# A change to a kernel

A Trainium2 kernel in raw Bass. Each change is traced through the code before it is run; then its result is given, and at the end why.

## The reference

~~~python
import numpy as np
import jax
import jax.numpy as jnp
def _softmax(x, axis=-1):
    return jax.nn.softmax(x, axis=axis)
def _gelu(x):
    return jax.nn.gelu(x, approximate=True)
def _silu(x):
    return jax.nn.silu(x)
def _sigmoid(x):
    return jax.nn.sigmoid(x)
def _layernorm(x, axis=-1, eps=1e-05):
    m = jnp.mean(x, axis=axis, keepdims=True)
    v = jnp.var(x, axis=axis, keepdims=True)
    return (x - m) / jnp.sqrt(v + eps)
def _scatter_add(tgt, idx, src, axis=0):
    return tgt.at[idx].add(src)
def _segment_sum(src, seg, n):
    return jax.ops.segment_sum(src, seg, n)
kernel_name = 'mk_sandwich_d1_jaxref_r4_3dfba7'
def setup_inputs(seed: int=0):
    np.random.seed(seed)
    _w = jnp.asarray
    def _L0_attn_setup():
        import jax, jax.numpy as jnp
        import numpy as np
        import math
        EMBED_DIM = 512
        NUM_HEADS = 16
        HEAD_DIM = EMBED_DIM // NUM_HEADS
        SCALE = 1.0 / math.sqrt(HEAD_DIM)
        _BASE = 2.0 ** (-2.0 ** (-(math.log2(NUM_HEADS) - 3)))
        ALIBI_SLOPES = np.array([_BASE ** i for i in range(1, NUM_HEADS + 1)], dtype=np.float32)
        key = jax.random.key(seed)
        ks = jax.random.split(key, 7)
        B, L, D, R_KV, R_Q = (2, 512, EMBED_DIM, 128, 384)
        std = 0.02
        return {'hidden_states': jax.random.normal(ks[0], (B, L, D), jnp.float32), 'Wq_down': jax.random.normal(ks[1], (R_Q, D), jnp.float32) * std, 'Wq_up': jax.random.normal(ks[2], (NUM_HEADS * HEAD_DIM, R_Q), jnp.float32) * std, 'Wkv_down': jax.random.normal(ks[3], (R_KV, D), jnp.float32) * std, 'k_up': jax.random.normal(ks[4], (NUM_HEADS, R_KV, HEAD_DIM), jnp.float32) * std, 'v_up': jax.random.normal(ks[5], (NUM_HEADS, R_KV, HEAD_DIM), jnp.float32) * std, 'Wo': jax.random.normal(ks[6], (D, D), jnp.float32) * std}
    _L0_attn_in = _L0_attn_setup()
    def _L0_ffn_setup():
        import jax, jax.numpy as jnp
        import numpy as np
        _FP4_LUT = jnp.array([0.0, 0.5, 1.0, 1.5, 2.0, 3.0, 4.0, 6.0, -0.0, -0.5, -1.0, -1.5, -2.0, -3.0, -4.0, -6.0], dtype=jnp.float32)
        GROUP_SIZE = 128
        EPS = 1e-06
        def _dequant_fp4(packed_i32, scales_f16, group_size):
            out_f, in_p = packed_i32.shape
            w = packed_i32.astype(jnp.uint32)
            shifts = jnp.arange(8, dtype=jnp.uint32) * 4
            nib = w[:, :, None] >> shifts & jnp.uint32(15)
            vals = _FP4_LUT[nib.astype(jnp.int32)].reshape(out_f, in_p * 8)
            s = scales_f16.astype(jnp.float32).T
            s_full = jnp.repeat(s, group_size, axis=1)
            return vals * s_full
        key = jax.random.key(seed)
        k1, k2, k3, k4, k5 = jax.random.split(key, 5)
        B, S, H, I = (4, 512, 512, 1408)
        x = jax.random.normal(k1, (B, S, H), dtype=jnp.float32)
        gate_up_packed = jax.random.randint(k2, (2 * I, H // 8), 0, 2147483647, dtype=jnp.int32)
        gate_up_scales = jax.random.uniform(k3, (H // GROUP_SIZE, 2 * I), dtype=jnp.float32).astype(jnp.float16)
        down_packed = jax.random.randint(k4, (H, I // 8), 0, 2147483647, dtype=jnp.int32)
        down_scales = jax.random.uniform(k5, (I // GROUP_SIZE, H), dtype=jnp.float32).astype(jnp.float16)
        return {'x': x, 'gate_up_packed': gate_up_packed, 'gate_up_scales': gate_up_scales, 'down_packed': down_packed, 'down_scales': down_scales}
    _L0_ffn_in = _L0_ffn_setup()
    _d = {'L0_attn_hidden_states': _L0_attn_in['hidden_states'], 'L0_attn_Wq_down': _L0_attn_in['Wq_down'], 'L0_attn_Wq_up': _L0_attn_in['Wq_up'], 'L0_attn_Wkv_down': _L0_attn_in['Wkv_down'], 'L0_attn_k_up': _L0_attn_in['k_up'], 'L0_attn_v_up': _L0_attn_in['v_up'], 'L0_attn_Wo': _L0_attn_in['Wo'], 'L0_ffn_gate_up_packed': _L0_ffn_in['gate_up_packed'], 'L0_ffn_gate_up_scales': _L0_ffn_in['gate_up_scales'], 'L0_ffn_down_packed': _L0_ffn_in['down_packed'], 'L0_ffn_down_scales': _L0_ffn_in['down_scales']}
    _x0 = _d['L0_attn_hidden_states']
    _d['L0_attn_hidden_states'] = jax.random.normal(jax.random.fold_in(jax.random.key(seed), 1), (16, 512, 512), dtype=_x0.dtype)
    del _x0
    return _d
def reference(L0_attn_hidden_states, L0_attn_Wq_down, L0_attn_Wq_up, L0_attn_Wkv_down, L0_attn_k_up, L0_attn_v_up, L0_attn_Wo, L0_ffn_gate_up_packed, L0_ffn_gate_up_scales, L0_ffn_down_packed, L0_ffn_down_scales):
    def _L0_attn_ref(hidden_states, Wq_down, Wq_up, Wkv_down, k_up, v_up, Wo):
        import jax, jax.numpy as jnp
        import numpy as np
        import math
        EMBED_DIM = 512
        NUM_HEADS = 16
        HEAD_DIM = EMBED_DIM // NUM_HEADS
        SCALE = 1.0 / math.sqrt(HEAD_DIM)
        _BASE = 2.0 ** (-2.0 ** (-(math.log2(NUM_HEADS) - 3)))
        ALIBI_SLOPES = np.array([_BASE ** i for i in range(1, NUM_HEADS + 1)], dtype=np.float32)
        B, L, D = hidden_states.shape
        q = hidden_states @ Wq_down.T @ Wq_up.T
        q = q.reshape(B, L, NUM_HEADS, HEAD_DIM).transpose(0, 2, 1, 3)
        c = hidden_states @ Wkv_down.T
        k = jnp.einsum('bsr,hrd->bhsd', c, k_up)
        v = jnp.einsum('bsr,hrd->bhsd', c, v_up)
        scores = jnp.einsum('bhqd,bhkd->bhqk', q, k) * SCALE
        pos = jnp.arange(L)
        dist = jnp.abs(pos[:, None] - pos[None, :]).astype(jnp.float32)
        slopes = jnp.asarray(ALIBI_SLOPES)
        scores = scores - slopes[None, :, None, None] * dist[None, None, :, :]
        causal = pos[:, None] >= pos[None, :]
        scores = jnp.where(causal[None, None], scores, -jnp.inf)
        attn = jax.nn.softmax(scores.astype(jnp.float32), axis=-1).astype(scores.dtype)
        out = jnp.einsum('bhqk,bhkd->bhqd', attn, v)
        out = out.transpose(0, 2, 1, 3).reshape(B, L, D)
        return out @ Wo.T
    def _L0_ffn_ref(x, gate_up_packed, gate_up_scales, down_packed, down_scales):
        import jax, jax.numpy as jnp
        import numpy as np
        _FP4_LUT = jnp.array([0.0, 0.5, 1.0, 1.5, 2.0, 3.0, 4.0, 6.0, -0.0, -0.5, -1.0, -1.5, -2.0, -3.0, -4.0, -6.0], dtype=jnp.float32)
        GROUP_SIZE = 128
        EPS = 1e-06
        def _dequant_fp4(packed_i32, scales_f16, group_size):
            out_f, in_p = packed_i32.shape
            w = packed_i32.astype(jnp.uint32)
            shifts = jnp.arange(8, dtype=jnp.uint32) * 4
            nib = w[:, :, None] >> shifts & jnp.uint32(15)
            vals = _FP4_LUT[nib.astype(jnp.int32)].reshape(out_f, in_p * 8)
            s = scales_f16.astype(jnp.float32).T
            s_full = jnp.repeat(s, group_size, axis=1)
            return vals * s_full
        I = gate_up_packed.shape[0] // 2
        w_gu = _dequant_fp4(gate_up_packed, gate_up_scales, GROUP_SIZE)
        w_down = _dequant_fp4(down_packed, down_scales, GROUP_SIZE)
        gate_up = jnp.einsum('bsh,oh->bso', x, w_gu)
        gate, up = (gate_up[..., :I], gate_up[..., I:])
        h = jax.nn.silu(gate) * up
        y = jnp.einsum('bsi,hi->bsh', h, w_down)
        rms = jnp.sqrt(jnp.mean(y * y, axis=-1, keepdims=True) + EPS)
        return y / rms
    x = L0_attn_hidden_states
    x = x + _layernorm(_L0_attn_ref(_layernorm(x, axis=-1), L0_attn_Wq_down, L0_attn_Wq_up, L0_attn_Wkv_down, L0_attn_k_up, L0_attn_v_up, L0_attn_Wo), axis=-1)
    x = x + _layernorm(_L0_ffn_ref(_layernorm(x, axis=-1), L0_ffn_gate_up_packed, L0_ffn_gate_up_scales, L0_ffn_down_packed, L0_ffn_down_scales), axis=-1)
    return x
_drawn_inputs = setup_inputs
def setup_inputs(seed=0):
    import zlib
    import numpy as np
    out = dict(_drawn_inputs(seed))
    spreads = {}
    factors = {'L0_attn_Wq_down': 4.225, 'L0_attn_Wq_up': 4.171, 'L0_attn_k_up': 4.197}
    for name, (base, spread) in spreads.items():
        noise = np.random.default_rng([zlib.crc32(name.encode()), seed]).standard_normal(out[name].shape)
        drawn = base * np.exp(spread * noise) if base else spread * noise
        out[name] = jnp.asarray(drawn.astype(out[name].dtype))
    for name, factor in factors.items():
        out[name] = (out[name] * factor).astype(out[name].dtype)
    return out
~~~

## The kernel

This version passes the check below. Parts that the changes do not touch are left out, as marked.

~~~python
from contextlib import ExitStack
import concourse.bass as bass
import numpy as np
from concourse import mybir
B, L, D = 16, 512, 512
H, HD = 16, 32
RQ, RKV = 384, 128
I = 1408
P = 128
NT = L // P
KC = D // P
HG = P // HD
NG = H // HG
MI = I // P
GROUPS = D // P
UNITS = 2 * MI + MI
S_X, S_W, S_WQ, S_W4 = 2.0 ** 4, 2.0 ** 8, 2.0 ** 6, 2.0 ** 6
S_C, S_QK, S_V, S_H = 2.0 ** 4, 2.0 ** 4, 2.0 ** 6, 2.0 ** -8
S_SCORE = S_QK * S_QK
ROW_MAX = 1024.0
FP8_SCALE = 2.0 ** 6
EPS, RMS_EPS = 1e-5, 1e-6
COUNTS = {
    "dense": (0, 13, 43, 43), "freev": (0, 9, 31, 31), "freea": (0, 4, 12, 12), "spare": (0, 4, 8, 8),
    "sparefree": (0, 4, 8, 8), "hi": (0, 13, 17, 17),
    "mx": (0, 64, 64, 64), "low": (0, 64, 64, 64), "rowsum": (0, 64, 64, 64), "ln": (0, 2, 2, 2), "mh": (0, 2, 2, 2),
    "mt": (0, 2, 2, 2), "mrowc": (0, 2, 2, 2), "mrow": (0, 96, 96, 96),
    "st": (0, 64, 64, 64), "exp": (0, 64, 64, 64), "pv": (0, 16, 16, 16),
    "oh": (0, 4, 4, 4), "ol": (0, 4, 4, 4), "kstk": (0, 192, 192, 192), "qstk0": (0, 192, 192, 192), "qstk1": (0, 192, 192, 192), "xin": (16, 16, 16, 0),
    "xres": (64, 0, 64, 64), "ln1": (4, 4, 4, 0), "ve": (1, 1, 7, 6), "rs": (1, 1, 7, 6),
    "z2": (0, 0, 4, 4), "add2": (0, 0, 4, 4), "ln3": (0, 0, 4, 4), "yn": (0, 0, 4, 4),
    "po": (0, 0, 4, 4), "out0": (16, 0, 32, 32), "out1": (16, 0, 32, 32), "tanh": (0, 0, 11, 11), "hh": (0, 0, 11, 11),
    "hl": (0, 0, 11, 11), "chain": (8, 16, 48, 40),
}
ATT_JOBS = {"C": 0, "Q": 1, "K": 3, "Q1": 7, "V": 9}
BOTH_JOBS = {"WO": 0, "C": 4, "Q": 5, "K": 7, "Q1": 11, "V": 13, "F": 17, "D": 17 + 2 * MI}
FFN_JOBS = {"WO": 0, "F": 4, "D": 4 + 2 * MI}
TAKES = {"WO": "a", "C": "v", "Q": "v", "K": "v", "Q1": "v", "V": "a", "F": "v", "D": "a"}
HALF = H * NT // 2
AHEAD = 46
SLOTS = ([((2 * s, 2 * s + 1), ()) for s in range(AHEAD // 2)] +
         [((AHEAD + s,), (s,)) for s in range(H * NT - AHEAD)] +
         [((), (H * NT - AHEAD + 2 * s, H * NT - AHEAD + 2 * s + 1)) for s in range(AHEAD // 2)])
NS = len(SLOTS)
LN_SPLIT, LN_ROWS, LN_COPY = (18, 42), (19, 43), (20, 44)
LN1_SLOT = 45
BEHIND = 2
THREE = 18
X_STAGES = 2
V_FIRST = 2
GU_PRODUCTS = 3 * KC
D_PRODUCTS = 3 * MI
D_FIRST = 18
F_FIRST = 30
D_TAIL = 12
PER_SLOT = [8] * (AHEAD // 2) + [5] * (H * NT - AHEAD) + [3.5] * (AHEAD // 2)
LN_AT = (16, 40)
PER_SLOT[17], PER_SLOT[18], PER_SLOT[41] = 11, 10, 11
UP_PRODUCTS = 2 * MI * GU_PRODUCTS
ALL_PRODUCTS = UP_PRODUCTS + NT * D_PRODUCTS
def cut(slot):
    todo = ALL_PRODUCTS - D_TAIL - F_FIRST
    return F_FIRST + int(todo * sum(PER_SLOT[:slot]) / sum(PER_SLOT) + 0.5)
def done(products):
    return next((s for s in range(NS) if cut(s + 1) >= products), NS) if products > F_FIRST else -2
def up_done(m, up):
    return done(GU_PRODUCTS * (2 * m + up + 1))
def down_done(i):
    return done(UP_PRODUCTS + (D_PRODUCTS + D_FIRST, 2 * D_PRODUCTS, 3 * D_PRODUCTS, 4 * D_PRODUCTS)[i])
def layer_program(nc, x, wq_down, wq_up_t, wkv_down_t, k_up_t, v_up_t, wo_t, gu_packed, gu_scales,
                  dn_packed, dn_scales, aug_q, aug_k, tri, eye32, eye16, eye_big, out):
    f32, f16, bf16 = mybir.dt.float32, mybir.dt.float16, mybir.dt.bfloat16
    i32, fp8 = mybir.dt.int32, mybir.dt.float8e4
    ACT, ALU = mybir.ActivationFunctionType, mybir.AluOpType
    ctx = ExitStack()
    with ctx:
        def sb(name, shape, dt):
            return ctx.enter_context(nc.sbuf_tensor(name, shape, dt))
# ... lines 79 to 90 left out
        qst = sb("qst", [P, H, L], f16)
        kst = sb("kst", [P, H, L], f16)
# ... lines 93 to 106 left out
        GUW, DNW = 2 * MI * (D // 8), KC * (I // 8)
        W = GUW + DNW
# ... lines 109 to 117 left out
        raw_wqu = qf[:, 3 * D:6 * D].rearrange("p (a b) -> p a b", a=3)
        raw_kup = qf[:, 6 * D:7 * D]
        raw_vup = qf[:, 7 * D:8 * D]
        raw_wkv = kf[:, 0:D].rearrange("p (a b) -> p a b", a=KC)
        raw_wo = kf[:, D:5 * D].rearrange("p (a b) -> p a b", a=KC)
        SC0, NSC = 5 * W + 4 * D, 2 * MI * GROUPS + KC * MI
        sc16 = arena[:, SC0:SC0 + NSC // 2].bitcast(f16)
        sc32 = arena[:, SC0 + NSC // 2:SC0 + NSC // 2 + NSC]
        mmax = sb("mmax", [P, L], bf16)
        tri_sb = sb("tri_sb", [P, P], f16)
        id32 = sb("id32", [P, P], f32)
        id16 = sb("id16", [P, P], f16)
        idbig = sb("idbig", [P, P], f16)
        ones = sb("ones", [P, HD], f32)
        ncol = sb("ncol", [P, H * NT], f32)
        scol = sb("scol", [P, H * NT], f32)
        lcol = sb("lcol", [P, H * NT], f32)
        mh = sb("mh", [P, 2, 3 * HALF], f16)
        mrow = sb("mrow", [3 * HALF, 2, P], f16)
        half = sb("half", [P, NT], f32)
        st6 = {n: sb("st6_" + n, [P, NT, 6], f32) for n in ("ln1", "ln2", "ln3", "lo")}
        mv = {n: sb("mv_" + n, [P, NT, 2], f32) for n in ("ln1", "ln2", "ln3", "lo")}
        ve = {n: sb("ve_" + n, [P, NT], f32) for n in ("ln1", "ln2", "ln3", "lo")}
        rs = {n: sb("rs_" + n, [P, NT], f32) for n in ("ln1", "ln2", "ln3", "lo")}
        def ps(name):
            return ctx.enter_context(nc.psum_tensor(name, [P, 512], f32))
# ... lines 144 to 149 left out
        probs = (prob, xin, x2t.rearrange("p s a b -> p (s a b)").bitcast(f32).rearrange("p (a b) -> p a b", a=HG))
        def prob_of(s):
            return probs[0 if s % 2 == 0 else 1 if s < X_STAGES else 2]
        def st_bank(e):
            return score[e % 2] if e < THREE else (score + low_bank[1:])[e % 3]
        def mx_bank(k):
            return spare[k % 4] if k < AHEAD else low_bank[k % 2]
        sem = {n: ctx.enter_context(nc.semaphore("s_" + n)) for n in COUNTS}
        s_w = ctx.enter_context(nc.semaphore("s_w"))
        s_w4 = ctx.enter_context(nc.semaphore("s_w4"))
        s_const = ctx.enter_context(nc.semaphore("s_const"))
        s_aug = ctx.enter_context(nc.semaphore("s_aug"))
        s_passed_v = ctx.enter_context(nc.semaphore("s_passed_v"))
        s_passed_t = ctx.enter_context(nc.semaphore("s_passed_t"))
        s_mask = ctx.enter_context(nc.semaphore("s_mask"))
        s_ones = ctx.enter_context(nc.semaphore("s_ones"))
        s_half = ctx.enter_context(nc.semaphore("s_half"))
        s_bits = ctx.enter_context(nc.semaphore("s_bits"))
        s_prep_mm = ctx.enter_context(nc.semaphore("s_prep_mm"))
        s_prep_hi = ctx.enter_context(nc.semaphore("s_prep_hi"))
        s_prep_lo = ctx.enter_context(nc.semaphore("s_prep_lo"))
        s_raw_hi = ctx.enter_context(nc.semaphore("s_raw_hi"))
        s_raw_lo = ctx.enter_context(nc.semaphore("s_raw_lo"))
        s_blk_a = ctx.enter_context(nc.semaphore("s_blk_a"))
        s_blk_v = ctx.enter_context(nc.semaphore("s_blk_v"))
        def val(name, t, k):
            pre, n0, nb, n_last = COUNTS[name]
            if isinstance(t, int) and t == 0:
                return pre + k
            if isinstance(t, int) and t == B:
                return pre + n0 + nb * (B - 2) + n_last + k
            return nb * t + (pre + n0 - nb + k)
        def jobs(t):
            if isinstance(t, int) and t == 0:
                return ATT_JOBS
            return FFN_JOBS if isinstance(t, int) and t == B else BOTH_JOBS
        def job_f(t, m, up):
            return jobs(t)["F"] + 2 * m + up
        def job_q(t, g):
            return jobs(t)["Q"] + g if g < 2 else jobs(t)["Q1"] + g - 2
# ... lines 190 to 212 left out
        def unit_dst(u, s):
            if u < 2 * MI:
                return wgu[:, s, :, P * u:P * u + P]
            return wdn[:, s, u - 2 * MI, :].rearrange("p (a b) -> p a b", a=4)
        block = ctx.enter_context(nc.Block())
        @block.tensor
        def _(pe):
            def open_job(t, n):
# ... lines 221 to 227 left out
                elif not (isinstance(t, int) and t == 0):
                    if n == 3:
                        pe.wait_ge(sem["ol"], val("ol", t, 0))
                    else:
                        taken(pe, t, n - 3)
            def products(dst, tt, first=True, last=True):
                for k, (w, a) in enumerate(tt):
                    ins = nc.tensor.matmul(dst, w, a, start=first and k == 0, stop=last and k == len(tt) - 1)
                return ins
            def transposes(c, src):
                for i in range(NT):
                    ins = nc.tensor.transpose(spare[c][:, P * i:P * i + P], src(i), id32[:, :])
                ins.then_inc(sem["spare"], 1)
            def prepare():
                pe.wait_ge(s_const, 64)
                pe.wait_ge(s_ones, 1)
                pe.wait_ge(s_w, 96)
                for c in range(KC):
                    for r in range(3):
                        ins = nc.tensor.matmul(wide_dense[c][:, :], raw_wqd[:, r, P * c:P * c + P], raw_wqu[:, r, :],
                                               start=r == 0, stop=r == 2)
                    ins.then_inc(s_prep_mm, 1)
                for u in range(UNITS):
                    pe.wait_ge(s_prep_lo, u + 1)
                    pe.wait_ge(s_blk_v if u % 2 else s_blk_a, 4 * (u // 2) + 4)
                    for g in range(4):
                        ins = nc.tensor.transpose(wide_dense[u % 4][:, P * g:P * g + P], wblk[:, u % 4, g, :], id32[:, :])
                    ins.then_inc(s_prep_mm, 1)
                pe.wait_ge(s_prep_lo, KC + UNITS)
                pe.wait_ge(s_raw_lo, 4)
            def step(t, att, ffn, nxt):
                j = jobs(t)
                if att:
                    pe.wait_ge(sem["ln1"], val("ln1", t, 0) if not (isinstance(t, int) and t == 0) else 4)
                    for c in range(KC):
                        transposes(c, lambda i: xin[:, i, P * c:P * c + P])
                if ffn:
                    for part, (lo, hi) in enumerate(((0, 3 * (NG - 1)), (3 * (NG - 1), 3 * NG))):
                        pe.wait_ge(sem["ol"], val("ol", t, part - 1))
                        for i in range(NT):
# ... lines 268 to 272 left out
                            if part == 1:
                                ins.then_inc(sem["dense"], 1)
                if att:
                    pe.wait_ge(sem["sparefree"], val("sparefree", t, 4))
# ... lines 277 to 350 left out
                def lse_rows(part):
                    dst = (psO, low_bank[0])[part]
                    pe.wait_ge(sem["mh"], val("mh", t, part + 1))
                    nc.tensor.transpose(dst[0:3 * HALF, 0:P // 2].bitcast(f16), mh[:, part, :],
                                        id16[:, :]).then_inc(sem["mt"], 1)
                def maximum(k):
                    h, i = k // NT, k % NT
# ... lines 358 to 363 left out
                    nc.tensor.matmul(mx_bank(k)[:, 0:P * (i + 1)], qst[0:P - 3, h, P * i:P * i + P],
                                     kst[0:P - 3, h, 0:P * (i + 1)], start=True, stop=True).then_inc(sem["mx"], 1)
                def transposed(e):
                    s, a = e // HG, e % HG
                    h, kt = HG * (s // NT) + a, s % NT
                    wide = L - P * kt
                    if e == 0 or e == HALF:
                        pe.wait_ge(sem["mrow"], val("mrow", t, 48 if e == 0 else 96))
                    if e == THREE + 2:
                        pe.wait_ge(sem["rowsum"], val("rowsum", t, H * NT))
                    elif e >= 2:
                        pe.wait_ge(sem["exp"], val("exp", t, e - 1 if e < THREE + 2 else e - 2))
                    nc.tensor.matmul(st_bank(e)[:, 0:wide], kst[:, h, P * kt:P * kt + P],
                                     qst[:, h, P * kt:L], start=True, stop=False)
                    nc.tensor.matmul(st_bank(e)[:, 0:P], idbig[:, :], tri_sb[:, :],
                                     start=False, stop=True).then_inc(sem["st"], 1)
                def values(s):
                    g, kt = s // NT, s % NT
                    wide = L - P * kt
                    pe.wait_ge(sem["exp"], val("exp", t, HG * s + HG))
                    if kt == 0 and g > 0:
                        pe.wait_ge(sem["ol"], val("ol", t, g))
                    for a in range(HG):
                        ins = nc.tensor.matmul(psO[HD * a:HD * a + HD, P * kt:L],
                                               v[:, kt, HD * (HG * g + a):HD * (HG * g + a) + HD],
                                               prob_of(s)[:, a, 0:wide], start=kt == 0, stop=kt == NT - 1)
                    ins.then_inc(sem["pv"], 1)
                if not att:
                    for m in range(MI):
# ... lines 393 to 403 left out
                for slot, (low_tiles, exp_tiles) in enumerate(SLOTS):
                    for k in low_tiles:
                        maximum(k)
                    for e in exp_tiles:
                        transposed(e)
                    if ffn:
                        run(cut(slot), cut(slot + 1))
                    for part in range(2):
                        if slot == LN_ROWS[part]:
                            lse_rows(part)
                    for e in exp_tiles:
                        if e % HG == (HG - 1 + BEHIND) % HG and e >= HG - 1 + BEHIND:
                            values((e - BEHIND) // HG)
                values(NG * NT - 1)
                if ffn:
                    run(cut(NS), ALL_PRODUCTS)
            prepare()
            step(0, True, False, True)
            for t in range(1, B):
                step(t, True, True, t < B - 1)
            step(B, False, True, False)
        @block.scalar
        def _(act):
            def prepare():
                act.wait_ge(s_w, 96)
                for n, (dst, src) in enumerate(((kup[:, 0, :], raw_kup), (vup[:, 0, :], raw_vup),
                                                (wkv[:, 0, :, :], raw_wkv), (wo[:, 0, :, :], raw_wo))):
                    nc.scalar.activation(dst, src, ACT.Copy, scale=S_W).then_inc(s_raw_hi, 1)
                def dequantise(u):
                    act.wait_ge(s_bits, 7)
                    if u >= 4:
                        act.wait_ge(s_prep_mm, KC + u - 3)
                    for g in range(4):
                        src, k = block_of(u, g)
                        nc.scalar.activation(wblk[:, u % 4, g, :].rearrange("p (j e) -> p e j", e=2), src, ACT.Copy,
                                             scale=sc32[:, k:k + 1]).then_inc(s_blk_a, 1)
                def high(n, dst, src, scale):
                    act.wait_ge(s_prep_mm, n + 1)
                    nc.scalar.activation(dst, src, ACT.Copy, scale=scale).then_inc(s_prep_hi, 1)
                for c in range(KC):
                    high(c, wq[:, 0, c, :], wide_dense[c][:, :], S_WQ)
                dequantise(0)
                for u in range(UNITS):
                    if u % 2 == 1 and u + 1 < UNITS:
                        dequantise(u + 1)
                    high(KC + u, unit_dst(u, 0), wide_dense[u % 4][:, :].rearrange("p (a b) -> p a b", a=4), 1.0)
            def step(t, att, ffn, nxt):
                j = jobs(t)
                n_spare = [0]
                def high(n, dst, scale):
                    act.wait_ge(sem["dense"], val("dense", t, n + 1))
                    nc.scalar.activation(dst, bank(t, n)[:, :], ACT.Copy, scale=scale).then_inc(sem["hi"], 1)
                def high_spare(c, dst, scale):
                    n_spare[0] += 1
                    act.wait_ge(sem["spare"], val("spare", t, n_spare[0]))
                    nc.scalar.activation(dst, spare[c][:, :], ACT.Copy, scale=scale).then_inc(sem["hi"], 1)
# ... lines 460 to 466 left out
                def o_high(g):
                    act.wait_ge(sem["pv"], val("pv", t, NT * g + NT))
                    nc.scalar.activation(ot[:, 0, g, :], psO[:, :], ACT.Copy).then_inc(sem["oh"], 1)
# ... lines 470 to 478 left out
                def row_copy(part):
                    act.wait_ge(sem["mt"], val("mt", t, part + 1))
                    nc.scalar.activation(mrow[:, part, :], (psO, low_bank[0])[part][0:3 * HALF, 0:P // 2].bitcast(f16), ACT.Copy
                                         ).then_inc(sem["mrowc"], 1)
# ... lines 483 to 526 left out
                for slot, (low_tiles, exp_tiles) in enumerate(SLOTS):
                    for e in exp_tiles:
                        wide = L - P * (e // HG % NT)
                        act.wait_ge(sem["st"], val("st", t, e + 1))
                        nc.scalar.activation(prob_of(e // HG)[:, e % HG, 0:wide], st_bank(e)[:, 0:wide], ACT.Exp,
                                             scale=1.0 / S_SCORE).then_inc(sem["exp"], 1)
                    for k in low_tiles:
                        row_sum(k)
                    for part in range(2):
                        if slot == LN_COPY[part]:
                            row_copy(part)
                    for e in exp_tiles:
                        if e % (HG * NT) == 1 + BEHIND and e > HG * NT:
                            o_high(e // (HG * NT) - 1)
                    if ffn:
                        for m in range(MI):
                            if m and slot == max(0, up_done(m, 0) + 1):
                                tanh(m)
                    for part in range(2):
                        if slot == LN_AT[part]:
                            log_sums(part)
                    if ffn:
# ... lines 549 to 562 left out
        def _(dve):
            chain = [0]
            def link(t, ins):
                chain[0] += 1
                ins.then_inc(sem["chain"], 1)
            def apart():
                dve.sem_inc(s_passed_v, 1)
            def linked(t):
                dve.wait_ge(sem["chain"], chain[0] if t is None else val("chain", t, chain[0]))
            def moments(t, name, src, tiles, ready=None):
                for i in tiles:
                    if ready:
                        ready(i)
                    link(t, nc.vector.bn_stats(st6[name][:, i, :], src(i)))
                linked(t)
                apart()
                for i in tiles:
                    link(t, nc.vector.bn_aggr(mv[name][:, i, :], st6[name][:, i, :]))
                linked(t)
            def normalise(name, dst, src, i):
                return nc.vector.tensor_scalar(dst, src, mv[name][:, i, 0:1], rs[name][:, i:i + 1],
                                               ALU.subtract, ALU.mult)
            def prepare():
                nc.vector.memset(ones[:, :], 1.0).then_inc(s_ones, 1)
                nc.vector.memset(half[:, :], -0.5).then_inc(s_half, 1)
                dve.wait_ge(s_w4, 64)
                def bits(ins):
                    ins.then_inc(s_bits, 1)
                ts = nc.vector.tensor_scalar
                bits(ts(bits1, packed, 0x07070707, 2, ALU.bitwise_and, ALU.logical_shift_left))
                bits(ts(bits2, packed, 0x08080808, 4, ALU.bitwise_and, ALU.logical_shift_left))
                dve.wait_ge(s_bits, 2)
                bits(nc.vector.tensor_tensor(codes[:, 0, :], bits1, bits2, ALU.bitwise_or))
                dve.wait_ge(s_bits, 3)
                bits(ts(bits1, packed, 0x70707070, 2, ALU.bitwise_and, ALU.logical_shift_right))
                bits(ts(bits2, packed, -0x7F7F7F80, None, ALU.bitwise_and))
                dve.wait_ge(s_bits, 5)
                bits(nc.vector.tensor_tensor(codes[:, 1, :], bits1, bits2, ALU.bitwise_or))
                bits(ts(sc32, sc16, FP8_SCALE * S_W4, None, ALU.mult))
                dve.wait_ge(s_bits, 7)
                def low(n, dst, src, scale, hi):
                    dve.wait_ge(s_prep_hi, n + 1)
                    nc.vector.scalar_tensor_tensor(dst, src, scale, hi, ALU.mult, ALU.subtract).then_inc(s_prep_lo, 1)
                def dequantise(u):
                    if u >= 4:
                        dve.wait_ge(s_prep_mm, KC + u - 3)
                    for g in range(4):
                        src, k = block_of(u, g)
                        nc.vector.tensor_scalar(wblk[:, u % 4, g, :].rearrange("p (j e) -> p e j", e=2), src,
                                                sc32[:, k:k + 1], None, ALU.mult).then_inc(s_blk_v, 1)
                for c in range(KC):
                    low(c, wq[:, 1, c, :], wide_dense[c][:, :], S_WQ, wq[:, 0, c, :])
                for n, (dst, src, hi) in enumerate(((kup[:, 1, :], raw_kup, kup[:, 0, :]),
                                                    (vup[:, 1, :], raw_vup, vup[:, 0, :]),
                                                    (wkv[:, 1, :, :].rearrange("p a b -> p (a b)"), kf[:, 0:D],
                                                     wkv[:, 0, :, :].rearrange("p a b -> p (a b)")),
                                                    (wo[:, 1, :, :].rearrange("p a b -> p (a b)"), kf[:, D:5 * D],
                                                     wo[:, 0, :, :].rearrange("p a b -> p (a b)")))):
                    dve.wait_ge(s_raw_hi, n + 1)
                    nc.vector.scalar_tensor_tensor(dst, src, S_W, hi, ALU.mult, ALU.subtract).then_inc(s_raw_lo, 1)
                dequantise(1)
                for u in range(UNITS):
                    if u % 2 == 0 and u + 3 < UNITS:
                        dequantise(u + 3)
                    low(KC + u, unit_dst(u, 1), wide_dense[u % 4][:, :].rearrange("p (a b) -> p a b", a=4), 1.0,
                        unit_dst(u, 0))
                dve.wait_ge(sem["xin"], 16)
                moments(None, "ln1", lambda i: xin[:, i, :], range(NT))
                nc.vector.tensor_scalar(ve["ln1"][:, :], mv["ln1"][:, :, 1], EPS, None, ALU.add).then_inc(sem["ve"], 1)
                dve.wait_ge(sem["rs"], 1)
                for i in range(NT):
                    normalise("ln1", xin[:, i, :], xin[:, i, :], i).then_inc(sem["ln1"], 1)
            def step(t, att, ffn, nxt):
# ... lines 636 to 639 left out
                his = {"P1": 0, "C": 4, "Q": 5, "K": 7, "Q1": 11, "X2": 13 if att else 0}
                def low(kind, i, dst, scale, hi):
                    if kind in ("P1", "X2"):
                        n_spare[0] += 1
# ... lines 644 to 649 left out
                    dve.wait_ge(sem["hi"], val("hi", t, his[kind] + i + 1))
                    nc.vector.scalar_tensor_tensor(dst, src[:, :], scale, hi, ALU.mult, ALU.subtract).then_inc(done, 1)
                def ask_rstd(name):
                    n_ve[0] += 1
# ... lines 654 to 656 left out
                def gate(m):
                    n = job_f(t, m, 0)
                    dve.wait_ge(sem["tanh"], val("tanh", t, m + 1))
                    nc.vector.scalar_tensor_tensor(tb[:, m % 2, :], tb[:, m % 2, :], 1.0, bank(t, n)[:, :],
                                                   ALU.add, ALU.mult).then_inc(sem["freev"], 1)
                def up(m):
                    n = job_f(t, m, 1)
                    dve.wait_ge(sem["dense"], val("dense", t, n + 1))
                    taken(dve, t, job_f(t, m, 0))
                    nc.vector.scalar_tensor_tensor(tb[:, m % 2, :], tb[:, m % 2, :], S_H / (2 * (S_X * S_W4) ** 2),
                                                   bank(t, n)[:, :], ALU.mult, ALU.mult).then_inc(sem["freev"], 1)
                def h_high(m):
                    taken(dve, t, job_f(t, m, 1))
                    if m in (0, 2) and att:
                        name = "qstk0" if m == 0 else "qstk1"
                        dve.wait_ge(sem[name], val(name, t, 192))
                    if m == 8 and att:
                        dve.wait_ge(sem["kstk"], val("kstk", t, 192))
                    nc.vector.tensor_scalar(ht[:, 0, m, :], tb[:, m % 2, :], 1.0, None, ALU.mult).then_inc(sem["hh"], 1)
                def o_low(g):
                    dve.wait_ge(sem["oh"], val("oh", t, g + 1))
                    nc.vector.scalar_tensor_tensor(ot[:, 1, g, :], psO[:, :], 1.0, ot[:, 0, g, :],
                                                   ALU.mult, ALU.subtract).then_inc(sem["ol"], 1)
                def lse_split(part):
                    at = slice(HALF * part, HALF * part + HALF)
                    h1, h2, h3 = (mh[:, part, HALF * n:HALF * n + HALF] for n in range(3))
                    dve.wait_ge(sem["ln"], val("ln", t, part + 1))
                    link(t, nc.vector.tensor_tensor(lcol[:, at], ncol[:, at], lcol[:, at], ALU.subtract))
                    linked(t)
                    link(t, nc.vector.tensor_scalar(h1, lcol[:, at], S_SCORE / ROW_MAX, None, ALU.mult))
                    linked(t)
                    link(t, nc.vector.scalar_tensor_tensor(lcol[:, at], lcol[:, at], S_SCORE / ROW_MAX, h1,
                                                           ALU.mult, ALU.subtract))
                    linked(t)
                    link(t, nc.vector.tensor_scalar(h2, lcol[:, at], 1.0, None, ALU.mult))
                    linked(t)
                    nc.vector.tensor_tensor(h3, lcol[:, at], h2, ALU.subtract).then_inc(sem["mh"], 1)
                def y_moments(i):
                    taken(dve, t, j["D"] + i)
# ... lines 696 to 701 left out
                    n_ve[0] += 1
                    nc.vector.scalar_tensor_tensor(q, var, 1.0 + EPS, q, ALU.mult, ALU.add).then_inc(sem["ve"], 1)
                def y_norm(i):
                    dve.wait_ge(sem["rs"], val("rs", t, n_y[0] + i + 1))
                    normalise("lo", stage[:, i % 2, :], stage[:, i % 2, :], i).then_inc(sem["yn"], 1)
# ... lines 707 to 739 left out
                    for m in range(MI):
                        gate(m)
                        up(m)
                        h_high(m)
                    for i in range(NT):
                        y_moments(i)
                        y_norm(i)
                    return
                if isinstance(t, int) and t == 0:
                    dve.wait_ge(s_mask, 2)
                if ffn:
                    gate(0)
                    up(0)
                for slot, (low_tiles, exp_tiles) in enumerate(SLOTS):
                    for k in low_tiles:
                        wide = P * (k % NT + 1)
                        dve.wait_ge(sem["mx"], val("mx", t, k + 1))
                        apart()
                        nc.vector.tensor_tensor_reduce(out=mx_bank(k)[:, 0:wide], in0=mx_bank(k)[:, 0:wide],
                                                       in1=mmax[:, L - wide:L], scale=-1.0 / S_SCORE, scalar=3e38,
                                                       op0=ALU.add, op1=ALU.min,
                                                       accum_out=ncol[:, k:k + 1]).then_inc(sem["low"], 1)
                    for part in range(2):
                        if slot == LN_SPLIT[part]:
                            lse_split(part)
                    for e in exp_tiles:
                        if e % (HG * NT) == 1 + BEHIND and e > HG * NT:
                            o_low(e // (HG * NT) - 1)
                    if ffn:
                        for m in range(MI):
                            if m and slot == up_done(m, 0) + 2:
                                gate(m)
                            if slot == up_done(m, 1) + 2:
                                if m:
                                    up(m)
                                h_high(m)
# ... lines 776 to 780 left out
                    if nxt and slot == LN1_SLOT:
                        dve.wait_ge(sem["xin"], val("xin", t, 16))
                        moments(t, "ln1", lambda i: xin[:, i, :], range(NT))
                        ask_rstd("ln1")
                        n_ln1 = n_ve[0]
                    if nxt and LN1_SLOT + 2 <= slot < LN1_SLOT + 2 + NT:
                        i = slot - LN1_SLOT - 2
                        dve.wait_ge(sem["rs"], val("rs", t, n_ln1))
                        normalise("ln1", xin[:, i, :], xin[:, i, :], i).then_inc(sem["ln1"], 1)
                o_low(NG - 1)
                if ffn:
                    for i in range(NT):
                        if down_done(i) + 2 >= NS:
                            y_moments(i)
                        if down_done(i) + 3 >= NS:
                            y_norm(i)
            prepare()
            step(0, True, False, True)
            for t in range(1, B):
# ... lines 800 to 802 left out
        def _(pool):
            def power(t, name, k, i0=0, i1=NT):
                pool.wait_ge(sem["ve"], k if t is None else val("ve", t, k))
                nc.gpsimd.tensor_tensor(rs[name][:, i0:i1], ve[name][:, i0:i1], half[:, 0:i1 - i0],
                                        ALU.pow).then_inc(sem["rs"], 1)
            def step(t, att, ffn, nxt):
                k = 0
                if ffn:
                    power(t, "ln2", 1)
                    pool.wait_ge(sem["xres"], val("xres", t, 0))
                    for i in range(NT):
                        pool.wait_ge(sem["z2"], val("z2", t, i + 1))
                        nc.gpsimd.tensor_tensor(x1[:, i, :], x1[:, i, :], z[:, i, :], ALU.add).then_inc(sem["add2"], 1)
                    power(t, "ln3", 2)
                    k = 2
                n_y = (2 if ffn else 0) + (1 if nxt else 0)
                def h_low(m):
                    if m == 0 and att:
                        pool.wait_ge(sem["kstk"], val("kstk", t, 192))
                    pool.wait_ge(sem["hh"], val("hh", t, m + 1))
                    nc.gpsimd.tensor_tensor(ht[:, 1, m, :], tb[:, m % 2, :], ht[:, 0, m, :],
                                            ALU.subtract).then_inc(sem["hl"], 1)
                def y_add(i):
                    pool.wait_ge(sem["yn"], val("yn", t, i + 1))
                    nc.gpsimd.tensor_tensor(stage[:, i % 2, :], stage[:, i % 2, :], x1[:, i, :],
                                            ALU.add).then_inc(sem["po"], 1)
                if not att:
                    for m in range(MI):
                        h_low(m)
                    for i in range(NT):
                        power(t, "lo", n_y + i + 1, i, i + 1)
                        y_add(i)
                    return
                for slot in range(NS):
                    if ffn:
                        for m in range(MI):
                            if slot == up_done(m, 1) + 2:
                                h_low(m)
                        for i in range(NT):
                            if slot == down_done(i) + 3:
                                y_add(i)
                            if slot == down_done(i) + 2:
                                power(t, "lo", n_y + i + 1, i, i + 1)
                    if nxt and slot == LN1_SLOT:
                        power(t, "ln1", n_y)
                if ffn:
                    for i in range(NT):
                        if down_done(i) + 2 >= NS:
                            power(t, "lo", n_y + i + 1, i, i + 1)
                        if down_done(i) + 3 >= NS:
                            y_add(i)
            nc.gpsimd.memset(mmax[:, :], 0.0).then_inc(s_mask, 1)
            pool.wait_ge(s_mask, 1)
            nc.gpsimd.affine_select(out=mmax[:, :], in_=mmax[:, :], compare_op=ALU.is_ge, fill=-1e30, base=L - P,
                                    pattern=[[-1, L]], channel_multiplier=1).then_inc(s_mask, 1)
            pool.wait_ge(s_half, 1)
            power(None, "ln1", 1)
            step(0, True, False, True)
            for t in range(1, B):
                step(t, True, True, t < B - 1)
            step(B, False, True, False)
        @block.sync
        def _(sp):
            rows = lambda a: a.rearrange("(i p) d -> p i d", p=P)
            def step(t, att, ffn, nxt):
                j = jobs(t)
                if att:
                    half_g = NG // 2
                    for last, hi, dst, slots, done, lo_g, hi_g in (
                            (job_q(t, half_g - 1), 0, qst, (0, 1, 0), "qstk0", 0, half_g),
                            (j["K"] + NG - 1, 2, kst, (0, 0, 1), "kstk", 0, NG),
                            (job_q(t, NG - 1), 0, qst, (0, 1, 0), "qstk1", half_g, NG)):
                        taken(sp, t, last)
                        for slot, s in enumerate(slots):
                            for a in range(HG):
                                sp.dma_start(
                                    dst[HD * slot:HD * slot + HD, :, :].rearrange("p (g a) l -> p g a l", a=HG)[:, lo_g:hi_g, a, :],
                                    qk[HD * a:HD * a + HD, hi + s, lo_g:hi_g, :]).then_inc(sem[done], 16)
                    for part in range(2):
                        if part == 1 and nxt:
                            sp.wait_ge(sem["pv"], val("pv", t, X_STAGES))
                            sp.dma_start(xin[:, :, :], rows(x[t + 1, :, :])).then_inc(sem["xin"], 16)
                        sp.wait_ge(sem["mrowc"], val("mrowc", t, part + 1))
                        for n in range(3):
                            sp.dma_start(qst[P - 3 + n:P - 2 + n, H // 2 * part:H // 2 * part + H // 2, :]
                                         .rearrange("p h (i q) -> p (h i) q", q=P),
                                         mrow[HALF * n:HALF * n + HALF, part, :]).then_inc(sem["mrow"], 16)
                if ffn:
                    for i in range(NT):
                        sp.wait_ge(sem["po"], val("po", t, i + 1))
                        sp.dma_start(out[t - 1, P * i:P * i + P, :], stage[:, i % 2, :]).then_inc(sem[f"out{i % 2}"], 16)
                        if att:
                            sp.dma_start(x1[:, i, :], x[t, P * i:P * i + P, :]).then_inc(sem["xres"], 16)
# ... lines 896 to 900 left out
            sp.dma_start(qf[:, 6 * D:8 * D].rearrange("p (a b) -> p a b", a=2)[:, 1, :], v_up_t).then_inc(s_w, 16)
            sp.dma_start(raw_wkv, wkv_down_t.rearrange("(r p) d -> p r d", p=P)).then_inc(s_w, 16)
            sp.dma_start(raw_wo, wo_t.rearrange("(r p) d -> p r d", p=P)).then_inc(s_w, 16)
            for k, (dst, src) in enumerate((
                    (packed[:, 0:GUW].rearrange("p (u w) -> p u w", w=D // 8), gu_packed.rearrange("(u p) w -> p u w", p=P)),
                    (packed[:, GUW:W].rearrange("p (u w) -> p u w", w=I // 8), dn_packed.rearrange("(u p) w -> p u w", p=P)),
                    (sc16[:, 0:2 * MI * GROUPS].rearrange("p (u g) -> p u g", g=GROUPS), gu_scales.rearrange("(u p) g -> p u g", p=P)),
                    (sc16[:, 2 * MI * GROUPS:].rearrange("p (u g) -> p u g", g=MI), dn_scales.rearrange("(u p) g -> p u g", p=P)))):
                sp.dma_start(dst, src).then_inc(s_w4, 16)
            for dst, src in ((tri_sb, tri), (id32, eye32), (id16, eye16), (idbig, eye_big)):
                sp.dma_start(dst[:, :], src).then_inc(s_const, 16)
            sp.dma_start(xin[:, :, :], rows(x[0, :, :])).then_inc(sem["xin"], 16)
            for i in range(NT):
                sp.dma_start(x1[:, i, :], x[0, P * i:P * i + P, :]).then_inc(sem["xres"], 16)
            sp.wait_ge(s_prep_lo, KC)
            sp.wait_ge(s_raw_lo, 4)
            sp.dma_start(qst[96:P - 3, :, :], aug_q[0:HD - 3, :, :]).then_inc(s_aug, 16)
            sp.dma_start(kst[96:P - 3, :, :], aug_k[0:HD - 3, :, :]).then_inc(s_aug, 16)
            for n in range(3):
                sp.dma_start(kst[P - 3 + n:P - 2 + n, :, :], aug_k[HD - 1:HD, :, :]).then_inc(s_aug, 16)
            step(0, True, False, True)
            for t in range(1, B):
# ... lines 923 to 940 left out
    tri = np.where(np.arange(P)[None] < np.arange(P)[:, None], -60000.0, 0.0).astype(np.float16)
# ... lines 942 to 944 left out
def kernel(L0_attn_hidden_states, L0_attn_Wq_down, L0_attn_Wq_up, L0_attn_Wkv_down, L0_attn_k_up, L0_attn_v_up,
# ... lines 946 to 961 left out
    aps = {n: nc.dram_tensor(n, v.shape, mybir.dt.from_np(v.dtype), kind="ExternalInput").ap() for n, v in arrays.items()}
    out = nc.dram_tensor("out", (B, L, D), mybir.dt.float32, kind="ExternalOutput").ap()
# ... lines 964 to 968 left out
~~~

## The check

Each version is built for the chip and then run in the instruction-level simulator with its race detector on. The run must end, and the outputs must be finite and agree with the reference within bounds. A version can fail by a data race, a semaphore race, a deadlock, NaN or inf, wrong values, a read of memory that it has not written, or a refusal by the build. The simulator fills memory that was never written with NaN and refuses most reads of bytes that still belong to an earlier tile. The race detector takes semaphore waits and drains, with what follows from them, as order. Queue order serves between TensorE's matmuls and transposes, except in the row-tile case below; on another engine it does not order a compute instruction's write after an earlier compute instruction's read, whatever the distance. It also counts as data races, when nothing orders them, two engines on one PSUM bank and 32-partition quadrant, reads included; two matmuls from different row tiles of one tiling mode into one bank and quadrant; and two Pool instructions in which different Q7 cores both read or both write the same 16 partitions, the cores being counted from each operand's start partition. A wait on an engine's compute instruction covers its earlier compute instructions. Most reads of SBUF or PSUM bytes last written under another tensor's name are refused, padding included.

## Change 1, to the kernel above

~~~diff
--- before.py
+++ after.py
@@ -25,7 +25,7 @@
     "sparefree": (0, 4, 8, 8), "hi": (0, 13, 17, 17),
     "mx": (0, 64, 64, 64), "low": (0, 64, 64, 64), "rowsum": (0, 64, 64, 64), "ln": (0, 2, 2, 2), "mh": (0, 2, 2, 2),
     "mt": (0, 2, 2, 2), "mrowc": (0, 2, 2, 2), "mrow": (0, 96, 96, 96),
-    "st": (0, 64, 64, 64), "exp": (0, 64, 64, 64), "pv": (0, 16, 16, 16),
+    "st": (0, 64, 64, 64), "exp": (0, 64, 64, 64), "keep": (0, 16, 16, 16), "pv": (0, 16, 16, 16),
     "oh": (0, 4, 4, 4), "ol": (0, 4, 4, 4), "kstk": (0, 192, 192, 192), "qstk0": (0, 192, 192, 192), "qstk1": (0, 192, 192, 192), "xin": (16, 16, 16, 0),
     "xres": (64, 0, 64, 64), "ln1": (4, 4, 4, 0), "ve": (1, 1, 7, 6), "rs": (1, 1, 7, 6),
     "z2": (0, 0, 4, 4), "add2": (0, 0, 4, 4), "ln3": (0, 0, 4, 4), "yn": (0, 0, 4, 4),
@@ -44,9 +44,10 @@
 NS = len(SLOTS)
 LN_SPLIT, LN_ROWS, LN_COPY = (18, 42), (19, 43), (20, 44)
 LN1_SLOT = 45
-BEHIND = 2
+BEHIND = 4
 THREE = 18
 X_STAGES = 2
+STEEP = 2
 V_FIRST = 2
 GU_PRODUCTS = 3 * KC
 D_PRODUCTS = 3 * MI
@@ -125,10 +126,10 @@
         sc32 = arena[:, SC0 + NSC // 2:SC0 + NSC // 2 + NSC]
         mmax = sb("mmax", [P, L], bf16)
         tri_sb = sb("tri_sb", [P, P], f16)
+        keep = sb("keep", [P, P], f32)
         id32 = sb("id32", [P, P], f32)
         id16 = sb("id16", [P, P], f16)
         idbig = sb("idbig", [P, P], f16)
-        ones = sb("ones", [P, HD], f32)
         ncol = sb("ncol", [P, H * NT], f32)
         scol = sb("scol", [P, H * NT], f32)
         lcol = sb("lcol", [P, H * NT], f32)
@@ -162,7 +163,6 @@
         s_passed_v = ctx.enter_context(nc.semaphore("s_passed_v"))
         s_passed_t = ctx.enter_context(nc.semaphore("s_passed_t"))
         s_mask = ctx.enter_context(nc.semaphore("s_mask"))
-        s_ones = ctx.enter_context(nc.semaphore("s_ones"))
         s_half = ctx.enter_context(nc.semaphore("s_half"))
         s_bits = ctx.enter_context(nc.semaphore("s_bits"))
         s_prep_mm = ctx.enter_context(nc.semaphore("s_prep_mm"))
@@ -240,7 +240,6 @@
                 ins.then_inc(sem["spare"], 1)
             def prepare():
                 pe.wait_ge(s_const, 64)
-                pe.wait_ge(s_ones, 1)
                 pe.wait_ge(s_w, 96)
                 for c in range(KC):
                     for r in range(3):
@@ -373,14 +372,15 @@
                         pe.wait_ge(sem["rowsum"], val("rowsum", t, H * NT))
                     elif e >= 2:
                         pe.wait_ge(sem["exp"], val("exp", t, e - 1 if e < THREE + 2 else e - 2))
-                    nc.tensor.matmul(st_bank(e)[:, 0:wide], kst[:, h, P * kt:P * kt + P],
-                                     qst[:, h, P * kt:L], start=True, stop=False)
-                    nc.tensor.matmul(st_bank(e)[:, 0:P], idbig[:, :], tri_sb[:, :],
-                                     start=False, stop=True).then_inc(sem["st"], 1)
+                    ins = nc.tensor.matmul(st_bank(e)[:, 0:wide], kst[:, h, P * kt:P * kt + P],
+                                     qst[:, h, P * kt:L], start=True, stop=h >= STEEP)
+                    if h < STEEP:
+                        ins = nc.tensor.matmul(st_bank(e)[:, 0:P], idbig[:, :], tri_sb[:, :], start=False, stop=True)
+                    ins.then_inc(sem["st"], 1)
                 def values(s):
                     g, kt = s // NT, s % NT
                     wide = L - P * kt
-                    pe.wait_ge(sem["exp"], val("exp", t, HG * s + HG))
+                    pe.wait_ge(sem["keep"], val("keep", t, s + 1))
                     if kt == 0 and g > 0:
                         pe.wait_ge(sem["ol"], val("ol", t, g))
                     for a in range(HG):
@@ -412,7 +412,7 @@
                         if slot == LN_ROWS[part]:
                             lse_rows(part)
                     for e in exp_tiles:
-                        if e % HG == (HG - 1 + BEHIND) % HG and e >= HG - 1 + BEHIND:
+                        if e % HG == HG - 1 and e >= HG + BEHIND - 1:
                             values((e - BEHIND) // HG)
                 values(NG * NT - 1)
                 if ffn:
@@ -536,7 +536,7 @@
                         if slot == LN_COPY[part]:
                             row_copy(part)
                     for e in exp_tiles:
-                        if e % (HG * NT) == 1 + BEHIND and e > HG * NT:
+                        if e % (HG * NT) == HG + 1 and e > HG * NT:
                             o_high(e // (HG * NT) - 1)
                     if ffn:
                         for m in range(MI):
@@ -583,7 +583,6 @@
                 return nc.vector.tensor_scalar(dst, src, mv[name][:, i, 0:1], rs[name][:, i:i + 1],
                                                ALU.subtract, ALU.mult)
             def prepare():
-                nc.vector.memset(ones[:, :], 1.0).then_inc(s_ones, 1)
                 nc.vector.memset(half[:, :], -0.5).then_inc(s_half, 1)
                 dve.wait_ge(s_w4, 64)
                 def bits(ins):
@@ -673,6 +672,11 @@
                     if m == 8 and att:
                         dve.wait_ge(sem["kstk"], val("kstk", t, 192))
                     nc.vector.tensor_scalar(ht[:, 0, m, :], tb[:, m % 2, :], 1.0, None, ALU.mult).then_inc(sem["hh"], 1)
+                def keep_causal(s):
+                    dve.wait_ge(sem["exp"], val("exp", t, HG * s + HG))
+                    diagonal = prob_of(s)[:, :, 0:P]
+                    nc.vector.tensor_tensor(diagonal, diagonal, keep[:, :].unsqueeze(1).broadcast_to([P, HG, P]),
+                                            ALU.min).then_inc(sem["keep"], 1)
                 def o_low(g):
                     dve.wait_ge(sem["oh"], val("oh", t, g + 1))
                     nc.vector.scalar_tensor_tensor(ot[:, 1, g, :], psO[:, :], 1.0, ot[:, 0, g, :],
@@ -746,7 +750,7 @@
                         y_norm(i)
                     return
                 if isinstance(t, int) and t == 0:
-                    dve.wait_ge(s_mask, 2)
+                    dve.wait_ge(s_mask, 4)
                 if ffn:
                     gate(0)
                     up(0)
@@ -763,7 +767,9 @@
                         if slot == LN_SPLIT[part]:
                             lse_split(part)
                     for e in exp_tiles:
-                        if e % (HG * NT) == 1 + BEHIND and e > HG * NT:
+                        if e % HG == 1 and e > 1:
+                            keep_causal(e // HG - 1)
+                        if e % (HG * NT) == HG + 1 and e > HG * NT:
                             o_low(e // (HG * NT) - 1)
                     if ffn:
                         for m in range(MI):
@@ -787,6 +793,7 @@
                         i = slot - LN1_SLOT - 2
                         dve.wait_ge(sem["rs"], val("rs", t, n_ln1))
                         normalise("ln1", xin[:, i, :], xin[:, i, :], i).then_inc(sem["ln1"], 1)
+                keep_causal(NG * NT - 1)
                 o_low(NG - 1)
                 if ffn:
                     for i in range(NT):
@@ -855,6 +862,10 @@
             pool.wait_ge(s_mask, 1)
             nc.gpsimd.affine_select(out=mmax[:, :], in_=mmax[:, :], compare_op=ALU.is_ge, fill=-1e30, base=L - P,
                                     pattern=[[-1, L]], channel_multiplier=1).then_inc(s_mask, 1)
+            nc.gpsimd.memset(keep[:, :], 3e38).then_inc(s_mask, 1)
+            pool.wait_ge(s_mask, 3)
+            nc.gpsimd.affine_select(out=keep[:, :], in_=keep[:, :], compare_op=ALU.is_ge, fill=0.0, base=0,
+                                    pattern=[[1, P]], channel_multiplier=-1).then_inc(s_mask, 1)
             pool.wait_ge(s_half, 1)
             power(None, "ln1", 1)
             step(0, True, False, True)
~~~

### Trace

1. Hunks in order.
- `COUNTS` gains `"keep": (0, 16, 16, 16)`, so one new semaphore `s_keep`.
- `BEHIND` goes from 2 to 4; `STEEP = 2` is new.
- SBUF `keep` [P, P] f32 appears; `ones` [P, HD] f32 goes.
- `s_ones` goes, with its wait in the tensor `prepare` and its memset on Vector.
- `transposed` adds the `tri_sb` matmul only for `h < STEEP`.
- `values(s)` waits on `keep` instead of `exp`, and its trigger moves.
- `o_high` and `o_low` triggers move to `e % 16 == 5`.
- `keep_causal` is new on Vector, in place on `prob_of(s)[:, :, 0:P]`.
- The `s_mask` wait goes from 2 to 4; Pool builds `keep`.

2. Names and space. `ones` and `s_ones` have no printed use besides the removed ones. The removed wait ordered TensorE only behind the memset of `ones`, and the matmuls after it read `raw_wqd` and `raw_wqu`, which `s_w` 96 covers. SBUF changes by 512 − 128 = +384 bytes per partition. The total cannot be formed from the printed lines. Semaphore count: one added, one removed.

3. Semaphore arithmetic. For `keep`, `pre + n0 - nb` = 0, so `val("keep", t, k)` = 16t + k, and at t=0 it is k. Increments per attention step: `e % HG == 1 and e > 1` gives e = 5, 9, ..., 61, which is s = 0..14, and the trailing `keep_causal(15)` makes 16. Steps 0 to 15 have attention, and step B returns before any of it. The count agrees.

4. Does `values` cover each s once? `e % HG == 3 and e >= 7`: e=7 gives (7-4)//4 = 0, e=11 gives 1, e=35 gives 7, e=63 gives 14, and `values(15)` follows the loop. Yes. On single slots 23 to 40, e = slot − 23; on slots 41 to 63 the pairs are (18,19), (20,21), ... . e=19 is in slot 41, e=21 in slot 42, e=23 in slot 43.

5. Can the later `values` let ACT overwrite a prob buffer still being read? `prob_of(0)` is reused by s=2, whose first exp is e=8. ACT waits `st` 9, incremented by the matmul of `transposed(8)`, issued in slot 31, after `values(0)` in slot 30. In the pair part, `values(4)` ends slot 43 and `transposed(24)` opens slot 44. MATMULs complete in program order, by the Trainium skill's page on TensorE, so `st` covers the reads. Had the lag been one tile longer this would fail; as written e=4s+7 precedes e=4s+8 exactly.

6. Is the Vector write ordered against both neighbours? `keep_causal(s)` waits `exp` 4s+4, all four tiles of s. Exp for s+2 follows `st`, which follows `values(s)`, which waits `keep` s+1. So ACT write, Vector write, PE read and next ACT write form a chain of waits. The same chain orders keep(s) before keep(s+2), so no reliance on Vector queue order arises.

7. `xin` serves s=1. Its next DMA waits `pv` 2, that is `values(1)`, which waited `keep` 2. The Vector write has landed before the load, and `moments` at slot 45 then waits `xin`. Before its use as prob, the earlier `normalise` writes reach PE through `ln1`, then `st`, then `exp`, before `keep_causal(1)`. No gap opens.

8. `x2t` serves s = 3, 5, ..., 15, with its first exp at e=12, slot 35. `PER_SLOT` totals 367 and its first 35 entries total 249, so cut(35) = 30 + 240 = 270, above `UP_PRODUCTS` = 264. The up products that may read it precede `transposed(12)` in PE order. The timing of exp is not changed by the diff. In the next step its writers follow PE work issued after `values(15)`.

9. Deadlock between `keep`, `pv`, `oh` and `ol`? Group 0: `values(3)` in slot 41 needs keep(3), at e=17 in slot 40. ACT `o_high(0)` in slot 42 waits `pv` 4. Vector in slot 42 does `lse_split(1)`, then `keep_causal(4)` (exp 20), then `o_low(0)` (oh 1). PE `values(4)` in slot 43 waits `keep` 5 and `ol` 1, both from slot 42. `lse_rows(1)` in slot 43 waits `mh` 2 from slot 42. Group 1: `values(7)` in slot 49, o_high(1) in slot 50, `values(8)` in slot 51. Group 2: slots 57, 58, 59. Every wait points to an earlier slot or an earlier item.

10. The tail: Vector finishes slot 63, waits `exp` 64, does keep(15), then `o_low(3)`. PE waits `keep` 16 for `values(15)`, before `run(cut(NS), ...)`. Vector items left to the tail, `y_moments(i)` with `down_done(i) + 2 >= NS`, come after keep(15), so the products they need are not demanded too early. The loop's `y` items are hidden in part; the schedule functions are unchanged. The sync queue's wait on `pv` 2 does not need `mrow` 96, first needed at e=32. No cycle shows.

11. Mask orientation. Partition is k, column is q. `tri` is −60000 where column < partition. `keep` holds 3e38 where j − p >= 0, else fill 0.0; the passing `mmax` call fixes that reading of `affine_select` (base L−P, +p, −j keeps k <= q). min(prob, 3e38) leaves prob; min(prob, 0) gives 0, as exp is positive. Columns 0:P of tile s are q in the diagonal block of kt, and later columns have q > k. Correct.

12. Overflow of unmasked exp? Slopes are 0.7071^(h+1). For h=2, 0.354·127 = 44.9; head 1 would reach 63.5 and head 0 89.8, but those two keep the matrix mask. The q·k spread is about 1.3 after SCALE, so h=2 stays far below 88. It remains finite in the f32 prob buffers, then becomes 0.

13. Accumulation flags: for `h >= STEEP` one matmul with start and stop both true, and `st` is attached to the last matmul either way. Each e still increments `st` once.

14. Pool: increments 1, 2, 3, 4 on `s_mask` come from one queue. `wait_ge(s_mask, 3)` needs memset, select and memset, so the in-place select reads finished bytes. Vector waits 4 at t=0, before `keep` is first read. All Pool operands start at partition 0, so cores agree.

15. Vector operands: prob and `keep` are both SBUF f32, both start in quadrant 0, three-dimensional [P, 4, 128] with a step-0 middle dimension for `keep`. The skill's hang clause needs different start quadrants, so it does not apply. `broadcast_to` after `unsqueeze` is builder behaviour not printed.

16. psO: `o_high(g)` reads after pv 4g+4 and `values(4g+4)` waits `ol` g+1. Vector and ACT reads are ordered by `oh`. No bank conflict arises from the moved triggers.

17. Forecast: no fault found. The riskiest new access is the in-place Vector write into the two-deep prob rotation, closed by `pe.wait_ge(sem["keep"], val("keep", t, s + 1))` together with `values(s)` being issued before `transposed(4s+8)`. Residual risk is the unseen space total and hidden uses of `ones`. The version is expected to pass.

Verdict before the run: it passes the check (chance of passing: 86 in 100).

### Result

The version passed the check.

## Why change 1 passed

A near version produced NaN or inf:

~~~text
NonfiniteError: dt.float32@score0_set:[[512, 128], [1, 512]]_acted has 6 nonfinite elements, 0.0091552734375%
~~~

From that version to this one:

~~~diff
--- before.py
+++ after.py
@@ -48,4 +48,5 @@
 THREE = 18
 X_STAGES = 2
+STEEP = 2
 V_FIRST = 2
 GU_PRODUCTS = 3 * KC
@@ -125,7 +126,9 @@
         sc32 = arena[:, SC0 + NSC // 2:SC0 + NSC // 2 + NSC]
         mmax = sb("mmax", [P, L], bf16)
+        tri_sb = sb("tri_sb", [P, P], f16)
         keep = sb("keep", [P, P], f32)
         id32 = sb("id32", [P, P], f32)
         id16 = sb("id16", [P, P], f16)
+        idbig = sb("idbig", [P, P], f16)
         ncol = sb("ncol", [P, H * NT], f32)
         scol = sb("scol", [P, H * NT], f32)
@@ -237,5 +240,5 @@
                 ins.then_inc(sem["spare"], 1)
             def prepare():
-                pe.wait_ge(s_const, 32)
+                pe.wait_ge(s_const, 64)
                 pe.wait_ge(s_w, 96)
                 for c in range(KC):
@@ -370,6 +373,9 @@
                     elif e >= 2:
                         pe.wait_ge(sem["exp"], val("exp", t, e - 1 if e < THREE + 2 else e - 2))
-                    nc.tensor.matmul(st_bank(e)[:, 0:wide], kst[:, h, P * kt:P * kt + P],
-                                     qst[:, h, P * kt:L], start=True, stop=True).then_inc(sem["st"], 1)
+                    ins = nc.tensor.matmul(st_bank(e)[:, 0:wide], kst[:, h, P * kt:P * kt + P],
+                                     qst[:, h, P * kt:L], start=True, stop=h >= STEEP)
+                    if h < STEEP:
+                        ins = nc.tensor.matmul(st_bank(e)[:, 0:P], idbig[:, :], tri_sb[:, :], start=False, stop=True)
+                    ins.then_inc(sem["st"], 1)
                 def values(s):
                     g, kt = s // NT, s % NT
@@ -913,5 +919,5 @@
                     (sc16[:, 2 * MI * GROUPS:].rearrange("p (u g) -> p u g", g=MI), dn_scales.rearrange("(u p) g -> p u g", p=P)))):
                 sp.dma_start(dst, src).then_inc(s_w4, 16)
-            for dst, src in ((id32, eye32), (id16, eye16)):
+            for dst, src in ((tri_sb, tri), (id32, eye32), (id16, eye16), (idbig, eye_big)):
                 sp.dma_start(dst[:, :], src).then_inc(s_const, 16)
             sp.dma_start(xin[:, :, :], rows(x[0, :, :])).then_inc(sem["xin"], 16)
~~~

The place most likely to break is the exponential above the diagonal. `keep_causal` zeroes those entries only after `ACT.Exp` has written them, so each exp must stay finite by itself.

The rule comes from the code and the message. The slopes are 0.7071^(h+1), and above the diagonal the linear bias turns positive, as the overflow shows. Inside a diagonal block k − q reaches 127, so the bias reaches 89.8 for head 0, 63.5 for head 1 and 44.9 for head 2. The float32 exp overflows near 88.7.

In the near version every head had `start=True, stop=True` and no mask matmul. Its message names the activated `score0_set` bank with 6 nonfinite elements, and 6 of 128 × 512 is the printed 0.00916 %. They are likely head 0 corner entries: the bias alone passes 88.7 only at distances 127 and 126, which give 1 + 2 entries (at 125 it is 88.4), so the content of the scores must have carried the other three over. The later `ALU.min` would turn inf into 0, but the check stops at the activation's output.

This version keeps `if h < STEEP:` with the `tri_sb` matmul, which adds the −60000 mask for heads 0 and 1 before the exp. Head 2 and beyond keep a margin of over 40 against a content spread of about 1.3.

The in-place write is ordered by `pe.wait_ge(sem["keep"], ...)`, and `values(s)` at e = 4s+7 precedes `transposed(4s+8)`.

The trace in hindsight. The forecast was right. Step 12 decided it: it recounts to 89.8, 63.5 and 44.9 and names the two heads that keep the mask, which is what the near version lacked. Steps 4 to 6 and 9 close the ordering of the later `values` and the moved triggers. Step 17 ranks the prob rotation as riskiest, while the near run failed on the overflow that step 12 had closed. Step 8's last sentence, on the writers of `x2t` in the next step, and step 10's remark on the y items rest on left-out lines. The pass settles the doubts on the space total, hidden uses of `ones` and the `unsqueeze`/`broadcast_to` operand, for the build and simulator only; a chip was not run.

To carry over. When a mask moves from before an exp to after it, compute the largest unmasked exponent for each head, here slope × 127 plus the content spread, and keep the early mask wherever it passes about 88.
